# Graph message passing: edge MLP, destination window sums, node MLP, normalization

A Trainium2 kernel in Tile, and a series of changes to it. Each change is traced through the code, then its result is given.

The kernel cuts the edges into groups of 512 and takes two groups a step. For each group it gathers rows of `atab` (of `x` for the first two groups, which then go through `w1`) by source with indirect DMAs, transposes them on the Tensor engine into PSUM banks, and adds the destination terms by matmuls of `btab` rows with one-hot `oht` tiles. The Scalar engine evacuates the sum through a Relu into `h1`, `second_layer` makes `h2`, and `sums` multiplies by the one-hot `oh` tiles to add edges into 32-node windows, which are turned and added into `acc`. Node stages then run the node MLP and the normalization, and a conditional loop repeats groups whose destinations exceed their windows. Tile derives the semaphores and hands out slots of the pools `const`, `ld`, `wk` and `banks`.

## The inputs

The reference program's inputs, by name, type and shape:

~~~text
x: float32 [6250, 128]
src: int32 [100000]
dst: int32 [100000]
L0_gnn_Wm1: float32 [256, 256]
L0_gnn_bm1: float32 [256]
L0_gnn_Wm2: float32 [256, 256]
L0_gnn_bm2: float32 [256]
L0_gnn_Wm3: float32 [256, 128]
L0_gnn_bm3: float32 [128]
L0_gnn_Wn1: float32 [256, 256]
L0_gnn_bn1: float32 [256]
L0_gnn_Wn2: float32 [256, 128]
L0_gnn_bn2: float32 [128]
~~~

## The kernel

This version passes the check below. Parts that the changes do not touch are left out, as marked.

~~~python
import math
from contextlib import ExitStack
import concourse.bass as bass
import concourse.tile as tile
from concourse import mybir
from concourse.bass import ds
from concourse.masks import make_identity
from concourse._compat import with_exitstack
F32 = mybir.dt.float32
BF16 = mybir.dt.bfloat16
I32 = mybir.dt.int32
AF = mybir.ActivationFunctionType
ALU = mybir.AluOpType
AX = mybir.AxisListType
ENG = mybir.EngineType
PSUM = bass.MemoryType.PSUM
DRAM = bass.MemoryType.DRAM
P = 128
EPS = 1e-5
NONE = 16384
WN = 32
WB = 21
LATE = 6
QUADS = 42 - LATE
HALVES = 54 - LATE
PAIRS = 80 - LATE
XS = 1
B_FIRST = 4
B_EARLY = 8
B_FROM = 10
# ... lines 31 to 48 left out
):
    nc = tc.nc
    N, D = x.shape
    E = src.shape[0]
    H = wm1.shape[1]
    HC = H // P
    GT = 4
    GE = GT * P
    HE = 2 * P
    NG = -(-E // GE)
    NGF = E // GE
    LAST = E - NGF * GE
    LT = -(-LAST // P)
    NT = -(-N // P)
    NTF = N // P
    NPAD = NT * P
    NQ = 2 * WN
    R = NG // 2
    assert D == P and HC == 2 and NG == NGF + 1 and NG == 2 * R and R <= P and NG % 4 == 0
    assert E % 16 == 0 and (N - 1) + N // 16 * WB + WB < NONE
    assert LT == 2 and N < NONE and GT * WN == P and NTF % 4 == 0 and NT == NTF + 1 and B_EARLY % 4 == 0
    assert N - 1 + WB + 1 <= NPAD and 3 * WB + 1 == NQ
    assert QUADS % 2 == 0 and LATE % 2 == 0 and QUADS < HALVES < PAIRS < R - LATE and (PAIRS - QUADS) % 2 == 0
    NACC = N + WN
    LE = LATE * 2 * GE
    GL = NG - 2 * LATE
    assert (E - LE) % 16 == 0 and GL % 4 == 0
    REGIONS = ((0, QUADS, GT), (QUADS, PAIRS, 2), (PAIRS, R - LATE, 1), (R - LATE, R - 2, GT), (R - 2, R, 2))
    wide_of = [n for r0, r1, n in REGIONS for _ in range(2 * (r1 - r0))]
    unit_at, units = [], 0
    for g in range(NG):
        unit_at.append(units)
        units += GT // wide_of[g]
    const = ctx.enter_context(tc.tile_pool(name="const", bufs=1))
    dram = ctx.enter_context(tc.tile_pool(name="dram", bufs=1, space=DRAM))
    srcT = const.tile([P, NG, GT], I32, name="srcT")
    srcX = const.tile([P, 2 * XS, GT], I32, name="srcX")
    srcP = const.tile([P, 4, GT], I32, name="srcP")
    dloc = const.tile([P, NG, GT], F32, name="dloc")
    starts_i = const.tile([WN + 1, NG * GT], I32, name="starts_i")
    tilei, uniti = starts_i[0:1], starts_i[WN:WN + 1]
    morei = const.tile([1, NG], I32, name="morei")
    again_i = const.tile([1, 1], I32, name="again_i")
    RT = 2 * GT
    least = const.tile([R, RT], F32, name="least")
    ints = const.tile([R, RT + 2], I32, name="ints")
    x_sb = const.tile([P, NT, D], F32, name="x_sb")
    xT = const.tile([P, NT * P], F32, name="xT")
    acc = const.tile([P, HC + 1, NACC], F32, name="acc")
    atab = dram.tile([NT * P, H], F32, name="atab")
    btab = dram.tile([NPAD, 3, H], BF16, name="btab")
    reltab = dram.tile([2, NG, HE], BF16, name="reltab")
    dpad = dram.tile([NG * GE], I32, name="dpad")
    basetab = dram.tile([NG * GT], F32, name="basetab")
    idle = const.tile([P, HE], BF16, name="idle")
    nc.vector.memset(idle, 0.0)
    ident = const.tile([P, P], F32, name="ident")
    make_identity(nc, ident)
    iota_n = const.tile([P, 1, WN], F32, name="iota_n")
    nc.gpsimd.iota(iota_n, pattern=[[0, 1], [1, WN]], base=0, channel_multiplier=0,
                   allow_small_or_imprecise_dtypes=True)
    iota_b = const.tile([P, 1, WN], F32, name="iota_b")
    nc.vector.tensor_copy(iota_b, iota_n)
    nc.vector.memset(iota_b[:, :, WB:], 4.0 * NONE)
    row_i = const.tile([P, 1], I32, name="row_i")
    nc.gpsimd.iota(row_i, pattern=[[0, 1]], base=0, channel_multiplier=1)
    in_pairs = const.tile([R, 1], F32, name="in_pairs")
    in_quads = const.tile([R, 1], F32, name="in_quads")
    in_halves = const.tile([R, 1], F32, name="in_halves")
    late = const.tile([R, 1], F32, name="late")
    nc.vector.tensor_scalar(late, row_i[:R], float(R - LATE), None, op0=ALU.is_ge)
    for t, n in ((in_pairs, PAIRS), (in_quads, QUADS), (in_halves, HALVES)):
        nc.vector.tensor_scalar(t, row_i[:R], float(n), None, op0=ALU.is_lt)
        nc.vector.tensor_add(t, t, late)
    nc.vector.scalar_tensor_tensor(in_quads, row_i[:R], float(R - 2), in_quads, op0=ALU.is_lt, op1=ALU.mult)
    NB = 2 * P
    pieces = [(max(n0, WN), min(n0 + NB, N)) for n0 in range(0, N, NB)] + [(0, WN)]
    def due_row(n1):
        u = math.sqrt(n1 / N)
        return math.ceil((u + 5.5 * math.sqrt(u * (1 - u) / E)) * E / (2 * GE))
    assert due_row(WN) > LATE
    due = [min(due_row(n1), R) - LATE for _, n1 in pieces[:-1]] + [R]
    ended = const.tile([R, 1], F32, name="ended")
    nc.vector.memset(ended, 0.0)
    made = const.tile([R, 1], F32, name="made")
    nc.vector.tensor_scalar(made, row_i[:R], float(P), float(-P - WB - 1), op0=ALU.mult, op1=ALU.add)
    nc.vector.tensor_scalar(made, made, float(B_FIRST * P - WB - 1), float(N - 1), op0=ALU.max, op1=ALU.min)
    p_i = const.tile([P, 1], I32, name="p_i")
# ... lines 137 to 140 left out
    iota_p = const.tile([P, 1], F32, name="iota_p")
    past = const.tile([P, 1], F32, name="past")
# ... lines 143 to 145 left out
    row_of = const.tile([P, 1], F32, name="row_of")
# ... lines 147 to 152 left out
    eps = const.tile([P, 1], F32, name="eps")
    nc.vector.memset(eps, EPS)
    zero = const.tile([P, 1], F32, name="zero")
    nc.vector.memset(zero, 0.0)
    def load_rows(eng, t, edges):
        row = 2 * GE
        last = (E - LE) // row
        for r0, r1, e in ((0, last // 16 * 16, LE), (last // 16 * 16, last, LE + last // 16 * 16 * row), (R - LATE, R, 0)):
            eng.dma_start(t[r0:r1, :], edges[e:e + (r1 - r0) * row].rearrange("(r e) -> r e", e=row))
        eng.dma_start(t[last:last + 1, :E - LE - last * row], edges[LE + last * row:].rearrange("(r e) -> r e", r=1))
        assert last + 1 == R - LATE and 64 <= last
    w1 = const.tile([P, 2, H], F32, name="w1")
    w2 = const.tile([P, HC, H], F32, name="w2")
    w3 = const.tile([P, HC, D], F32, name="w3")
    b1 = const.tile([P, HC], F32, name="b1")
    b2 = const.tile([P, HC], F32, name="b2")
    nb2 = const.tile([P, 1, H], F32, name="nb2")
    b3 = const.tile([P, 1], F32, name="b3")
    b23 = const.tile([P, 1], F32, name="b23")
    bu1 = const.tile([P, HC], F32, name="bu1")
    wu1 = const.tile([P, 2, H], F32, name="wu1")
    wu2 = const.tile([P, HC, D], F32, name="wu2")
    bu2 = const.tile([P, 1, D], F32, name="bu2")
    x_flat = x_sb.rearrange("p t d -> p (t d)")
    NH = GT * (H + 1)
    h2s = [x_flat[:, k * NH:(k + 1) * NH].rearrange("p (j h) -> p j h", j=GT) for k in range(4)]
    SPARE = 4 * NH
# ... lines 180 to 183 left out
    def node_part(k, at, n):
        at = SPARE + k % 2 * 4 * NB + at * NB
        return x_flat[:, at:at + n * NB]
    acc_flat = acc.rearrange("p c n -> p (c n)")
    def scratch(at, n, p=P):
        return acc_flat[:p, at:at + n]
# ... lines 190 to 192 left out
    AT = 2 * NACC
    dst_f = scratch(AT + 5 * 2 * GE, 2 * GE, R).rearrange("r (s e) -> r s e", s=2)
    BT = 2 * GE * (XS + 1)
# ... lines 196 to 212 left out
    def b_terms(t0, pbt, bt, rest):
        for last in (False, True):
            b_term(t0, pbt, bt, rest, last)
    def row_of_table(ap, n, k):
        return ap[:, :n * k].rearrange("o (r k) -> o r k", k=k)
    def first_rows():
        with nc.allow_non_contiguous_dma(reason="a few numbers a row"):
            nc.sync.dma_start(row_of_table(tilei, R, RT), ints[:, :RT])
    def more_rows():
        with nc.allow_non_contiguous_dma(reason="a few numbers a row"):
            u = 0
            for r0, r1, n in REGIONS:
                k = RT // n
                nc.sync.dma_start(row_of_table(uniti[:, u:], r1 - r0, k), ints[r0:r1, 0:RT:n])
                u += (r1 - r0) * k
            assert u == units
            nc.sync.dma_start(row_of_table(morei, R, 2), ints[:, RT:])
            nc.sync.dma_start(basetab.rearrange("(r k) -> r k", k=RT), least)
    edge = ExitStack()
    ld = edge.enter_context(tc.tile_pool(name="ld", bufs=4, side="right"))
    halves = [slice(h * NQ, (h + 1) * NQ) for h in range(2)]
    def places(q):
        rb = ld.tile([P, 4, HE], BF16, name="places", bufs=2)
        for h, half in enumerate(halves):
            rows = reltab[h, 4 * q:4 * q + 4].rearrange("(o g) e -> o g e", o=1)
            nc.sync.dma_start(rb[half], rows.to_broadcast([NQ, 4, HE]))
        return rb
    with tc.tile_pool(name="prep", bufs=1) as prep, tc.tile_pool(name="pp", bufs=3, space=PSUM) as pp, tc.tile_pool(
        name="pb", bufs=5, space=PSUM
    ) as pb:
        src_i, dst_i = (scratch(AT + k * 2 * GE, 2 * GE, R).bitcast(I32) for k in range(2))
        real, src_f, rel = (scratch(AT + k * 2 * GE, 2 * GE, R) for k in (2, 3, 4))
        assert AT + 6 * 2 * GE <= 3 * NACC
        tail = (E - LE) % (2 * GE)
        HEAD = 2 * XS * GT
        src_h = prep.tile([HEAD, P], I32, name="src_h")
        src_hf = prep.tile([HEAD, P], F32, name="src_hf")
        nc.vector.memset(src_i[64:, tail:], 0)
        nc.vector.memset(dst_i[64:, tail:], NONE)
        with tc.high_priority():
            nc.scalar.dma_start(w1, wm1.rearrange("(k p) h -> p k h", p=P))
            xb = x[:NTF * P, :].rearrange("(b p i) d -> p b i d", p=P, i=4)
            for i0 in (0, 2):
# ... lines 256 to 259 left out
            for n in (4, 8, 8, 8, 8, 8):
# ... lines 261 to 264 left out
                if t == 16:
                    load_rows(nc.sync, dst_i, dst)
                elif t == 32:
                    load_rows(nc.sync, src_i, src)
            assert t == NTF
            nc.sync.dma_start(x_sb[:N - NTF * P, NTF, :], x[NTF * P:, :])
        with nc.allow_non_contiguous_dma(reason="a bias, one value a partition"):
            nc.scalar.dma_start(b1, bm1.rearrange("(c p) -> p c", p=P))
        nc.sync.dma_start(nb2[:, 0, :], bm2.rearrange("(o h) -> o h", o=1).to_broadcast([P, H]))
        nc.sync.dma_start(w2, wm2.rearrange("(k p) h -> p k h", p=P))
        nc.vector.memset(xT[:, N:], 0.0)
        most = prep.tile([R, RT], F32, name="most")
        span_i = prep.tile([R, RT], I32, name="span_i")
        more = prep.tile([R, 2, RT], F32, name="more")
        offs = prep.tile([R, 2, RT], F32, name="offs")
        first_of = prep.tile([R, RT], F32, name="first_of")
        worst = prep.tile([R, 2, 2], F32, name="worst")
        def by_tile(ap):
            return ap.rearrange("r (k e) -> r k e", e=P)
        def index_work():
# ... lines 285 to 292 left out
            nc.vector.tensor_sub(most, most, least)
            nc.vector.tensor_scalar(span_i, most, 5.0, 0.0, op0=ALU.subtract, op1=ALU.max)
            nc.vector.tensor_scalar(span_i, span_i, 4, None, op0=ALU.logical_shift_right)
            nc.vector.tensor_copy(more[:, 0], span_i)
            pair, quad = offs[:, 0], offs[:, 1]
# ... lines 298 to 303 left out
            nc.vector.tensor_sub(quad, quad, pair)
            nc.vector.tensor_scalar(quad, quad, in_quads, None, op0=ALU.mult)
            nc.vector.scalar_tensor_tensor(quad, pair, in_pairs, quad, op0=ALU.mult, op1=ALU.add)
            nc.vector.tensor_scalar(pair, pair, in_halves, None, op0=ALU.mult)
            nc.vector.tensor_sub(first_of, least, pair)
            yield
            nc.vector.tensor_tensor(by_tile(rel.bitcast(BF16)[:, :2 * GE]), by_tile(dst_i),
                                    first_of.rearrange("r (k o) -> r k o", o=1).to_broadcast([R, RT, P]),
                                    op=ALU.subtract)
            nc.sync.dma_start(reltab.rearrange("h (r s) e -> r s h e", s=2),
                              rel.bitcast(BF16)[:, :2 * GE].rearrange("r (s h e) -> r s h e", s=2, h=2))
            yield
            for s in range(2):
                nc.vector.tensor_copy(src_f[:, s * GE:(s + 1) * GE].rearrange("r (u q e) -> r u q e", u=GT, q=GT),
                                      src_i[:, s * GE:(s + 1) * GE].rearrange("r (q u e) -> r u q e", q=GT, u=GT))
            yield
            over = more[:, 1]
            nc.vector.tensor_add(over, most, quad)
            nc.vector.tensor_add(first_of, most, pair)
            nc.vector.scalar_tensor_tensor(over, over, float(WB - WN), first_of, op0=ALU.add, op1=ALU.max)
            nc.vector.tensor_scalar(over, over, float(WB - 1), None, op0=ALU.subtract)
            nc.vector.scalar_tensor_tensor(over, quad, -1.0, over, op0=ALU.mult, op1=ALU.max)
            nc.vector.scalar_tensor_tensor(over, pair, -1.0, over, op0=ALU.mult, op1=ALU.max)
            nc.vector.tensor_scalar(first_of, least, ended, -1.0, op0=ALU.subtract, op1=ALU.mult)
            nc.vector.tensor_tensor(over, over, first_of, op=ALU.max)
            nc.vector.scalar_tensor_tensor(first_of, most, 1.0 - WN, least, op0=ALU.add, op1=ALU.add)
            nc.vector.scalar_tensor_tensor(over, first_of, late, over, op0=ALU.mult, op1=ALU.max)
            nc.vector.tensor_reduce(worst, more.rearrange("r t (s j) -> r t s j", s=2), AX.X, ALU.max)
            nc.vector.tensor_scalar(worst[:, 1], worst[:, 1], 0.0, 1.0, op0=ALU.max, op1=ALU.min)
            nc.vector.tensor_copy(ints[:, :RT], least)
            nc.vector.scalar_tensor_tensor(ints[:, RT:], worst[:, 0], 1.0, worst[:, 1], op0=ALU.add, op1=ALU.mult)
# ... lines 335 to 347 left out
        BLOCKS = -(-NT // 4)
        a_rows = [scratch(NACC + k * GT * H, GT * H).rearrange("p (i h) -> p i h", i=GT) for k in range(NACC // (GT * H))]
        def heads():
            ph = pp.tile([P, HEAD], F32, name="ph", tag="pp")
            nc.tensor.transpose(ph, src_hf, ident[:HEAD, :HEAD])
            nc.vector.tensor_copy(srcX.rearrange("p g j -> p (g j)"), ph)
            for g in range(2 * XS):
                for j in range(GT):
                    nc.gpsimd.indirect_dma_start(
                        out=x_rows[g][:, j, :], out_offset=None, in_=x[:, :],
                        in_offset=bass.IndirectOffsetOnAxis(ap=srcX[:, g, j:j + 1], axis=0))
        def products(t0, m, k):
            pbt = pb.tile([P, 2, H], F32, name="pbt")
            for a in range(m):
                nc.tensor.matmul(pbt[:, a, :], xT[:, (t0 + a) * P:(t0 + a + 1) * P], w1[:, k, :],
                                 start=True, stop=True)
            return pbt
        def a_table(t0, copy, rows):
            m = min(2, NT - t0)
            copy(rows[:, t0 % 4:t0 % 4 + m], products(t0, m, 0)[:, :m])
        def a_store(t0, rows):
            m = min(4, NT - t0)
            nc.sync.dma_start(atab[t0 * P:(t0 + m) * P, :].rearrange("(p i) h -> p i h", p=P), rows[:, :m])
        def turn(t0):
            m = min(4, NT - t0)
            pt = pp.tile([P, 4, P], F32, name="pt", tag="pp")
            for i in range(m):
                n = min(P, N - (t0 + i) * P)
                nc.tensor.transpose(pt[:, i, :n], x_sb[:n, t0 + i, :], ident[:n, :n])
            w = min(m * P, N - t0 * P)
            cut = 2 * P if t0 == 0 else w
            for copy, a, b in ((nc.scalar.copy, 0, cut), (nc.vector.tensor_copy, cut, w)):
                if a < b:
                    copy(xT[:, t0 * P + a:t0 * P + b], pt.rearrange("p i n -> p (i n)")[:, a:b])
        def source_columns(s):
            ps = pp.tile([P, GT, R], F32, name="ps", tag="pp")
            for j in range(GT):
                nc.tensor.transpose(ps[:, j, :], src_f[:, s * GE + j * P:s * GE + (j + 1) * P], ident[:R, :R])
            nc.vector.tensor_copy(srcT.rearrange("p (r s) j -> p s j r", s=2)[:, s], ps)
        def x_turn(g):
            px, xt = pp.tile([P, GT * P], F32, name="px", tag="pp"), x_turned[g % 2]
            for j in range(GT):
                nc.tensor.transpose(px[:, j * P:(j + 1) * P], x_rows[g][:, j, :], ident)
            (nc.vector.tensor_copy if g % 2 else nc.scalar.copy)(xt, px)
            return xt
        busy = pp.tile([P, 2, HE], F32, name="busy", tag="pp")
# ... lines 394 to 401 left out
        for i in range(BLOCKS):
# ... lines 403 to 415 left out
            if BLOCKS - 7 <= i < BLOCKS - 5:
                t0, rest = (0, b_more) if i == BLOCKS - 7 else (2, b_last)
                early.append((t0, products(t0, 2, 1), b_first, rest))
                b_term(*early[-1], False)
            if i == BLOCKS - 5:
                first_places = places(0)
                for parts in early:
                    b_term(*parts, True)
        for _ in work:
            pass
        assert XS == 1 and B_FIRST == 4 and B_EARLY == 8
        xts = {g: x_turn(g) for g in range(2 * XS)}
        nc.vector.tensor_scalar(nb2, nb2, -1.0, None, op0=ALU.mult)
    def late_loads():
        nc.sync.dma_start(w3, wm3.rearrange("(k p) h -> p k h", p=P))
        nc.sync.dma_start(wu1, wn1.rearrange("(k p) h -> p k h", p=P))
        with nc.allow_non_contiguous_dma(reason="a bias, one value a partition"):
            nc.sync.dma_start(b2, bm2.rearrange("(c p) -> p c", p=P))
            nc.sync.dma_start(b3, bm3.rearrange("(c p) -> p c", p=P))
            nc.sync.dma_start(bu1, bn1.rearrange("(c p) -> p c", p=P))
        nc.sync.dma_start(wu2, wn2.rearrange("(k p) h -> p k h", p=P))
    with edge, tc.tile_pool(name="wk", bufs=2) as wk, tc.tile_pool(name="banks", bufs=8, space=PSUM) as banks:
        h2s.append(wk.tile([P, GT, H + 1], F32, name="h2_more", bufs=1))
        for t in h2s:
            nc.vector.memset(t[:, :, H:], 1.0)
        def bank():
            return banks.tile([P, 2, H], F32, name="bank")
        def flat_bank():
            return bank().rearrange("p t h -> p (t h)")
        def gather(idx):
            ag = ld.tile([P, GT, H], F32, name="rows")
            for j in range(GT):
                nc.gpsimd.indirect_dma_start(
                    out=ag[:, j, :], out_offset=None, in_=atab[:, :],
                    in_offset=bass.IndirectOffsetOnAxis(ap=idx[:, j:j + 1], axis=0))
            return ag
        def fetch(firsts, nk):
            bw = ld.tile([P, 2, H], BF16, name="terms", bufs=6)
            for j in range(0, len(firsts), 2 // nk):
                terms = btab[ds(firsts[j], WB + 1)].rearrange("n c h -> (n c) h")
                nc.sync.dma_start(bw[halves[j // 2], j % 2, :], terms[:NQ])
            return bw
        def hot_rows(rb):
            oht = wk.tile([P, 2, HE], BF16, name="oht")
            nc.vector.tensor_scalar(oht, rb, iota_p, None, op0=ALU.is_equal)
            return oht
        def hot_nodes(dl, ng, iota):
            oh = wk.tile([P, 2, GT, WN], F32, name="oh", bufs=6)
            nc.vector.tensor_tensor(oh[:, :ng].rearrange("p g j n -> p (g j) n"),
                                    iota.to_broadcast([P, ng * GT, WN]),
                                    dl.rearrange("p (j o) -> p j o", o=1).to_broadcast([P, ng * GT, WN]),
                                    op=ALU.is_equal)
            return oh
        quarters = [slice(q * WN, (q + 1) * WN) for q in range(GT)]
        def open_layers(ags, nts, xs=None):
            ph = [bank().rearrange("p g (c e) -> p g c e", c=HC) for _ in range(max(nts))]
            for i, nt in enumerate(nts):
                for c in range(HC):
                    if xs is not None:
                        for q in range(nt):
                            nc.tensor.matmul(ph[q][:, i, c], w1[:, 0, c * P:(c + 1) * P], xs[i][:, q * P:(q + 1) * P],
                                             start=(i == 0 and c == 0), stop=False, skip_group_check=True)
                        continue
                    for u in range(GT):
                        for q in range(nt):
                            nc.tensor.matmul(ph[q][:, i, c, u * WN:(u + 1) * WN],
                                             ags[i][quarters[q], u, c * P:(c + 1) * P],
                                             ident[quarters[q], quarters[q]], is_transpose=True,
                                             start=(i == 0 and c == 0 and u == 0), stop=False, skip_group_check=True)
            return ph
        def first_layer(ph, i, bw, oht, nt, nk):
            for c in range(HC):
                for k in range(2):
                    for h in range(nt // 2):
                        nc.tensor.matmul(ph[2 * h + k][:, i, c], bw[halves[h], k % nk, c * P:(c + 1) * P],
                                         oht[halves[h], k * P:(k + 1) * P], start=False, stop=True,
                                         skip_group_check=True)
            h1 = wk.tile([P, HC, GE], F32, name="h1", bufs=3)
            for q in range(nt):
                for c in range(HC):
                    nc.scalar.activation(h1[:, c, q * P:(q + 1) * P], ph[q][:, i, c], AF.Relu, bias=b1[:, c:c + 1])
            return h1
        def second_layer(h1, h2, nt):
            for j0 in range(0, nt, 2):
                ph2 = bank()
                for j in range(j0, j0 + 2):
                    for c in range(HC):
                        nc.tensor.matmul(ph2[:, j - j0, :], h1[:, c, j * P:(j + 1) * P],
                                         w2[:, c, :], start=(c == 0), stop=(c == HC - 1))
                nc.vector.tensor_tensor(h2[:, j0:j0 + 2, :H], ph2, nb2.to_broadcast([P, 2, H]), op=ALU.max)
                if j0 == 0:
                    add_some()
        def sums(banks):
            pgs = []
            for windows in banks:
                pg = flat_bank()
                for t in range(max(map(len, windows))):
                    for w, tiles in enumerate(windows):
                        oh, h2 = tiles[t]
                        nc.tensor.matmul(pg[w * WN:(w + 1) * WN, :H + 1], oh, h2, start=(t == 0),
                                         stop=(t == len(tiles) - 1), skip_group_check=True)
                pgs.append(pg)
            return pgs
        def part_of(pgs, nts):
            part = wk.tile([P, 2, H + 1], F32, name="part", bufs=1)
            for i, (pg, nt) in enumerate(zip(pgs, nts)):
                nc.scalar.copy(part[:nt * WN, i], pg[:nt * WN, :H + 1])
            return part
        def turned(part, nts):
            pts = [flat_bank()[:, :2 * (HC + 1) * NQ].rearrange("p (g c q) -> p g c q", g=2, q=NQ) for _ in range(2)]
            for i, nt in enumerate(nts):
                for c in range(HC + 1):
                    for h in range(nt // 2):
                        rows = (part[halves[h], i, c * P:(c + 1) * P] if c < HC
                                else part[halves[h], i, H:].to_broadcast([NQ, P]))
                        nc.tensor.matmul(pts[h][:, i, c, :], rows, ident[halves[h], halves[h]], is_transpose=True,
                                         start=True, stop=True, skip_group_check=True)
            return pts
        adds = []
        def add_up(pts, firsts, nts):
            for h in range(2):
                for i in range(len(nts)):
                    for j in range(2 * h, min(2 * h + 2, nts[i])):
                        k = j % 2 * WN
                        adds.append((acc[:, :, ds(firsts[i][j], WN)], pts[h][:, i, :, k:k + WN]))
        def add_some(n=GT):
            for window, pt in adds[:n]:
                nc.vector.tensor_add(window, window, pt)
            del adds[:n]
        def load_bases(ap, n, engine):
            _, firsts = nc.values_load_multi_w_load_instructions(
                ap[:, :n], engines=(engine,), min_val=0, max_val=N - 1,
                skip_runtime_bounds_check_because="the least of a window's destinations, or that "
                "and further windows, held to the nodes")
            return list(firsts)
        NP = NG // 2
        NTS = [LT if g == GL - 1 else GT for g in range(NG)]
        st = {}
        def nk_of(g):
            return 1 if g < 2 * HALVES or g >= GL else 2
        def make_hot(p):
            ohts[p] = hot_rows(rels[p // 2][:, 2 * (p % 2):2 * (p % 2) + 2])
            make_nodes(p)
        def make_nodes(p):
            ohs[p] = hot_nodes(dloc[:, 2 * p:2 * p + 2, :].rearrange("p g j -> p (g j)"), 2, iota_n)
        def units_of(g):
            q, n = g // 2, wide_of[g]
            tiles = [(ohs[q][:, g % 2, j, :], h2s[g % len(h2s)][:, j, :]) for j in range(NTS[g])]
            return [tiles[j:j + n] for j in range(0, NTS[g], n)]
        PIECE = -(-NACC // 8)
        clears = [acc[:, c, k * PIECE:min((k + 1) * PIECE, NACC)] for c in reversed(range(HC + 1)) for k in range(8)]
        def clear(n):
            for k in range(n):
                if k % 2:
                    nc.scalar.copy(clears[0], zero.to_broadcast(list(clears[0].shape)))
                else:
                    nc.vector.memset(clears[0], 0.0)
                clears.pop(0)
        def shape_of(k):
            n0, n1 = pieces[k]
            n = 1 if n1 == N or n1 - n0 == WN else 2
            return n1 - n0, n, (n1 - n0) // n
        def strided(ap, k):
            w, n, r = shape_of(k)
            return ap.rearrange("p (n i) -> p i n", i=n)
        def x_of(k):
            n0, n1 = pieces[k]
            if n1 == N:
                return xT[:, n0:n1]
            at = n0 // (2 * NB) * 2 * NB
            part = slice((n0 - at) // 4, (n1 - at) // 4)
            if n1 - n0 == WN:
                return xT[:, at:at + 2 * NB].rearrange("p (q n) -> p q n", q=4)[:, :, part]
            return xT[:, at:at + 2 * NB].rearrange("p (j i n) -> p i j n", j=2, i=2)[:, :, :, part]
        def rows_of(tab, k):
            n0, n1 = pieces[k]
            return tab[n0:n1, :].rearrange("(p i) d -> p i d", i=shape_of(k)[1])
        def node_stage(k, apart):
            n0, n1 = pieces[k]
            w, n, r = shape_of(k)
            xr = wk.tile([P, 2, D], F32, name="xr")
# ... lines 597 to 633 left out
            y = wk.tile([P, 2, D], F32, name="y")
            nc.vector.tensor_add(y[:r, :n], xr[:r, :n], pot[:r, :n])
            stats = wk.tile([P, 2, 6], F32, name="stats")
            mv = wk.tile([P, 2, 2], F32, name="mv")
# ... lines 638 to 640 left out
            sd = wk.tile([P, 2], F32, name="sd")
# ... lines 642 to 644 left out
            rs = wk.tile([P, 2], F32, name="rs")
            nc.vector.reciprocal(rs[:r, :n], sd[:r, :n])
            sh = wk.tile([P, 2], F32, name="sh")
# ... lines 648 to 652 left out
        def sources(g):
            return srcP[:, g % 4, :] if g > 4 and g % 2 else srcT[:, g, :]
        def pace(g):
            return srcP[:, g % 4, :], srcT[:, g, :]
# ... lines 657 to 662 left out
        B_STEPS = B_FROM + 2 * (NT - B_EARLY) + 2
# ... lines 664 to 671 left out
        def turn_sums(turning, at):
            if turning:
                part, gs, nws = turning
                firsts = [load_bases(uniti[0:1, unit_at[k]:unit_at[k] + n], n, ENG.DVE) for k, n in zip(gs, nws)]
                add_up(turned(part, nws), firsts, nws)
                if at > NG:
                    add_some(len(adds))
        def late_weights():
            late_loads()
            none = wk.tile([16, (NG * GE - E) // 16], I32, name="none", bufs=1)
            nc.vector.memset(none, NONE)
            for to, rows in ((dpad[E - LE:GL * GE], none), (dpad[:E - LE], dst[LE:]), (dpad[GL * GE:], dst[:LE])):
                nc.sync.dma_start(to.rearrange("(p e) -> p e", p=16),
                                  rows if rows is none else rows.rearrange("(p e) -> p e", p=16))
            nc.sync.dma_start(bu2[:, 0, :], bn2.rearrange("(o h) -> o h", o=1).to_broadcast([P, D]))
        def made_weights():
            most_more = wk.tile([1, 1], F32, name="most_more", bufs=1)
            nc.vector.tensor_reduce(most_more, morei, AX.X, ALU.max)
            nc.vector.tensor_scalar(again_i, most_more, 1.0, None, op0=ALU.min)
            pb3 = bank().rearrange("p t h -> p (t h)")[:, :1]
            for c in range(HC):
                nc.tensor.matmul(pb3, w3[:, c, :], b2[:, c:c + 1], start=(c == 0), stop=(c == HC - 1))
            nc.vector.tensor_add(b23, b3, pb3)
        turning = None
        rels[0] = first_places
        next_four, opened = [], []
        def first_step():
            opened[:] = open_layers(None, NTS[:2], [xts.pop(0), xts.pop(1)])
            ohts[0] = hot_rows(rels[0][:, :2])
            for h in range(2):
                pd = flat_bank()[:, :GT * R].rearrange("p (j r) -> p j r", j=GT)
                for j in range(GT):
                    nc.tensor.transpose(pd[:, j, :], dst_f[:, h, j * P:(j + 1) * P], ident[:R, :R])
                nc.scalar.copy(dloc.rearrange("p (r s) j -> p s j r", s=2)[:, h], pd)
            make_nodes(0)
            for t0, rest in zip(range(B_FIRST, B_EARLY, 2), (b_more, b_last)):
                pbt = bank()
                for a in range(2):
                    nc.tensor.matmul(pbt[:, a, :], xT[:, (t0 + a) * P:(t0 + a + 1) * P], w1[:, 1, :],
                                     start=True, stop=True)
                next_four.append((t0, pbt, b_next, rest))
        def next_rows():
            for last in (False, True):
                for parts in next_four:
                    b_term(*parts, last)
        def node_step(k):
            if k in begins:
                nodes.append(node_stage(begins[k], begins[k] + 2 < len(pieces)))
            nodes[:] = [stage for stage in nodes if next(stage, nodes) is not nodes]
        def job_of(k, turning):
            if k in jobs:
                gs = jobs.pop(k)
                units_now = [[w for i in ks for w in units_of(i)] for ks in gs]
                nws = [len(u) for u in units_now]
                pgs = sums(units_now)
                turning = turn_sums(turning, k)
                turning = part_of(pgs, nws), [ks[0] for ks in gs], nws
            return turning
        for g in range(-4, NG + 14, 2):
            for i in range(g + 4, min(g + 6, NG)):
                terms[i] = fetch(load_bases(tilei[0:1, i * GT:(i + 1) * GT], NTS[i], ENG.SP), nk_of(i))
            if g < -2:
                continue
            if (g + 2) % 4 == 0 and g + 6 < NG:
                rels[(g + 6) // 4] = places((g + 6) // 4)
            if g < 0:
                continue
            if g >= NG:
                turning = turn_sums(turning, g)
            if g == 0:
                first_step()
            if 0 < g < NG:
                opened[:] = open_layers([rows.pop(k) for k in (g, g + 1)], NTS[g:g + 2])
            for k in (g, g + 1):
                if k < NG:
                    s = st[k] = {}
                    s["h1"] = first_layer(opened, k % 2, terms.pop(k), ohts[k // 2][:, k % 2], NTS[k], nk_of(k))
                    if k == 0:
                        next_rows()
                    if k == 2:
                        nc.scalar.copy(*pace(5))
                    if 2 * XS <= k + 2 < NG:
                        rows[k + 2] = gather(sources(k + 2))
            if g + 2 < NG:
                make_hot(g // 2 + 1)
            if g < NG:
                turning = turn_sums(turning, g)
            for k in (g, g + 1):
                if k > NG + 1:
                    turning = turn_sums(turning, k)
                if 0 <= k - 1 < NG:
                    second_layer(st.pop(k - 1)["h1"], h2s[(k - 1) % len(h2s)], NTS[k - 1])
                if k < NG:
                    node_step(k)
                else:
                    turning = job_of(k, turning)
                if k % 2 == 0 and 2 <= k and k + 5 < NG:
                    nc.vector.tensor_copy(*pace(k + 5))
                if k >= NG:
# ... lines 771 to 777 left out
            t0 = B_EARLY + (g - B_FROM) // 2
            if g >= B_FROM and (g - B_FROM) % 4 == 0 and t0 < NT:
                pbt = bank()
                for a in range(min(2, NT - t0)):
                    nc.tensor.matmul(pbt[:, a, :], xT[:, (t0 + a) * P:(t0 + a + 1) * P], w1[:, 1, :],
                                     start=True, stop=True)
                b_terms(t0, pbt, b_rows, b_rest)
            if g == 18:
# ... lines 786 to 798 left out
        with tc.If(again > 0, preferred_fallthrough_block=True, label="again"):
            with tc.For_i(0, NG, 1) as g:
# ... lines 801 to 803 left out
                dcol = wk.tile([P, GT], I32, name="dcol", bufs=1)
                bcol = wk.tile([P, GT], F32, name="bcol", bufs=1)
                dl = wk.tile([P, GT], F32, name="dl", bufs=1)
                db = wk.tile([P, HE], I32, name="db", bufs=1)
                with nc.allow_non_contiguous_dma(reason="a destination a partition"):
                    nc.sync.dma_start(dcol, dpad[ds(g * GE, GE)].rearrange("(j p) -> p j", p=P))
                for h, half in enumerate(halves):
                    nc.sync.dma_start(db[half], dpad_row[:, ds(g * GE + h * HE, HE)].to_broadcast([NQ, HE]))
                nc.sync.dma_start(bcol, basetab.rearrange("(o t) -> o t", o=1)[:, ds(g * GT, GT)].to_broadcast([P, GT]))
                nc.vector.tensor_sub(dl, dcol, bcol)
                with tc.For_i(0, more, 1):
                    idx = wk.tile([P, GT], I32, name="idx")
                    nc.vector.tensor_copy(idx, srcT[:, ds(g, 1), :].rearrange("p o j -> p (o j)"))
                    pbc = wk.tile([P, 2], F32, name="pbc")
                    for h, half in enumerate(halves):
                        nc.vector.tensor_scalar(pbc[half], bcol[half, 2 * h:2 * h + 2], iota_p[half], None, op0=ALU.add)
                    ti = wk.tile([1, GT], I32, name="ti")
                    nc.vector.tensor_scalar_min(ti, tilei[0:1, ds(g * GT, GT)], float(N - 1))
                    ag, bw = gather(idx), fetch(load_bases(ti, GT, ENG.SP), 2)
                    oht = wk.tile([P, 2, HE], BF16, name="oht")
                    for k in range(2):
                        nc.vector.tensor_scalar(oht[:, 0, k * P:(k + 1) * P], db[:, k * P:(k + 1) * P], pbc[:, k:k + 1],
                                                None, op0=ALU.is_equal)
                    oh = hot_nodes(dl, 1, iota_b)
                    h1 = first_layer(open_layers([ag], [GT]), 0, bw, oht[:, 0], GT, 2)
                    second_layer(h1, h2s[0], GT)
                    part = part_of(sums([[[(oh[:, 0, j, :], h2s[0][:, j, :])] for j in range(GT)]]), [GT])
                    add_up(turned(part, [GT]), [load_bases(ti, GT, ENG.DVE)], [GT])
                    add_some()
                    for t, by in ((tilei[0:1, ds(g * GT, GT)], float(WB)), (bcol, float(WB)), (dl, -float(WB))):
                        nc.vector.tensor_scalar(t, t, by, None, op0=ALU.add)
            for k in range(len(pieces)):
                for _ in node_stage(k, False):
                    pass
_INS = ['x', 'src', 'dst', 'L0_gnn_Wm1', 'L0_gnn_bm1', 'L0_gnn_Wm2', 'L0_gnn_bm2', 'L0_gnn_Wm3',
        'L0_gnn_bm3', 'L0_gnn_Wn1', 'L0_gnn_bn1', 'L0_gnn_Wn2', 'L0_gnn_bn2']
_OUTS = [((6250, 128), 'float32')]
def kernel(**inputs):
    import numpy as _np
    import concourse.bacc as _bacc
    import concourse.tile as _tile
    from concourse import mybir as _mybir
    from concourse.bass_utils import run_bass_kernel_spmd as _run
    nc = _bacc.Bacc("TRN2", target_bir_lowering=False, num_devices=1)
    arrays, args = {}, []
    for name in _INS:
        a = _np.ascontiguousarray(inputs[name])
        arrays[f"in_{name}_dram"] = a
        args.append(nc.dram_tensor(f"in_{name}_dram", a.shape, _mybir.dt.from_np(a.dtype), kind="ExternalInput").ap())
    for i, (shape, dtype) in enumerate(_OUTS):
        dt = _mybir.dt.from_np(_np.dtype(dtype))
        args.append(nc.dram_tensor(f"out_{i}_dram", shape, dt, kind="ExternalOutput").ap())
# ... lines 856 to 861 left out
~~~

## The check

Each version is built for the chip and then run in the instruction-level simulator with its race detector on. The run must end, and the outputs must be finite and agree with the reference within bounds. A version can fail by a data race (a PSUM bank conflict among them), a semaphore race, a deadlock, NaN or inf, wrong values, a read of memory that it has not written, or a refusal by the build. The simulator fills memory that was never written with NaN and refuses most reads of bytes that still belong to an earlier tile. Tile gives a tile its slot at its first write; tiles of one tag take their slots in the order in which the code first writes them, while other ready work may be reordered; a deadlock over slots is found when the kernel is built.

## Change 1, to the kernel above

This one passes the check and is taken as given; some later changes start from it.

~~~diff
--- before.py
+++ after.py
@@ -84,7 +84,7 @@
     srcT = const.tile([P, NG, GT], I32, name="srcT")
     srcX = const.tile([P, 2 * XS, GT], I32, name="srcX")
     srcP = const.tile([P, 4, GT], I32, name="srcP")
-    dloc = const.tile([P, NG, GT], F32, name="dloc")
+    dloc = const.tile([P, NG, GT], BF16, name="dloc")
     starts_i = const.tile([WN + 1, NG * GT], I32, name="starts_i")
     tilei, uniti = starts_i[0:1], starts_i[WN:WN + 1]
     morei = const.tile([1, NG], I32, name="morei")
@@ -100,8 +100,6 @@
     reltab = dram.tile([2, NG, HE], BF16, name="reltab")
     dpad = dram.tile([NG * GE], I32, name="dpad")
     basetab = dram.tile([NG * GT], F32, name="basetab")
-    idle = const.tile([P, HE], BF16, name="idle")
-    nc.vector.memset(idle, 0.0)
     ident = const.tile([P, P], F32, name="ident")
     make_identity(nc, ident)
     iota_n = const.tile([P, 1, WN], F32, name="iota_n")
@@ -245,6 +243,8 @@
         assert AT + 6 * 2 * GE <= 3 * NACC
         tail = (E - LE) % (2 * GE)
         HEAD = 2 * XS * GT
+        idle = prep.tile([P, HE], BF16, name="idle")
+        nc.vector.memset(idle, 0.0)
         src_h = prep.tile([HEAD, P], I32, name="src_h")
         src_hf = prep.tile([HEAD, P], F32, name="src_hf")
         nc.vector.memset(src_i[64:, tail:], 0)
@@ -460,7 +460,7 @@
             nc.vector.tensor_scalar(oht, rb, iota_p, None, op0=ALU.is_equal)
             return oht
         def hot_nodes(dl, ng, iota):
-            oh = wk.tile([P, 2, GT, WN], F32, name="oh", bufs=6)
+            oh = wk.tile([P, 2, GT, WN], F32, name="oh", bufs=5)
             nc.vector.tensor_tensor(oh[:, :ng].rearrange("p g j n -> p (g j) n"),
                                     iota.to_broadcast([P, ng * GT, WN]),
                                     dl.rearrange("p (j o) -> p j o", o=1).to_broadcast([P, ng * GT, WN]),
@@ -490,11 +490,15 @@
                         nc.tensor.matmul(ph[2 * h + k][:, i, c], bw[halves[h], k % nk, c * P:(c + 1) * P],
                                          oht[halves[h], k * P:(k + 1) * P], start=False, stop=True,
                                          skip_group_check=True)
-            h1 = wk.tile([P, HC, GE], F32, name="h1", bufs=3)
-            for q in range(nt):
+        def first_relus(ph, nts):
+            n = len(nts)
+            h1 = wk.tile([P, HC, 2, GE], F32, name="h1")
+            for q in range(max(nts)):
                 for c in range(HC):
-                    nc.scalar.activation(h1[:, c, q * P:(q + 1) * P], ph[q][:, i, c], AF.Relu, bias=b1[:, c:c + 1])
-            return h1
+                    m = sum(q < nt for nt in nts)
+                    nc.scalar.activation(h1[:, c, :m, q * P:(q + 1) * P], ph[q][:, :m, c], AF.Relu,
+                                         bias=b1[:, c:c + 1])
+            return [h1[:, :, i] for i in range(n)]
         def second_layer(h1, h2, nt):
             for j0 in range(0, nt, 2):
                 ph2 = bank()
@@ -744,14 +748,15 @@
                 opened[:] = open_layers([rows.pop(k) for k in (g, g + 1)], NTS[g:g + 2])
             for k in (g, g + 1):
                 if k < NG:
-                    s = st[k] = {}
-                    s["h1"] = first_layer(opened, k % 2, terms.pop(k), ohts[k // 2][:, k % 2], NTS[k], nk_of(k))
+                    first_layer(opened, k % 2, terms.pop(k), ohts[k // 2][:, k % 2], NTS[k], nk_of(k))
                     if k == 0:
                         next_rows()
                     if k == 2:
                         nc.scalar.copy(*pace(5))
                     if 2 * XS <= k + 2 < NG:
                         rows[k + 2] = gather(sources(k + 2))
+            if g < NG:
+                st[g], st[g + 1] = first_relus(opened, NTS[g:g + 2])
             if g + 2 < NG:
                 make_hot(g // 2 + 1)
             if g < NG:
@@ -760,7 +765,7 @@
                 if k > NG + 1:
                     turning = turn_sums(turning, k)
                 if 0 <= k - 1 < NG:
-                    second_layer(st.pop(k - 1)["h1"], h2s[(k - 1) % len(h2s)], NTS[k - 1])
+                    second_layer(st.pop(k - 1), h2s[(k - 1) % len(h2s)], NTS[k - 1])
                 if k < NG:
                     node_step(k)
                 else:
@@ -825,7 +830,9 @@
                         nc.vector.tensor_scalar(oht[:, 0, k * P:(k + 1) * P], db[:, k * P:(k + 1) * P], pbc[:, k:k + 1],
                                                 None, op0=ALU.is_equal)
                     oh = hot_nodes(dl, 1, iota_b)
-                    h1 = first_layer(open_layers([ag], [GT]), 0, bw, oht[:, 0], GT, 2)
+                    ph = open_layers([ag], [GT])
+                    first_layer(ph, 0, bw, oht[:, 0], GT, 2)
+                    h1, = first_relus(ph, [GT])
                     second_layer(h1, h2s[0], GT)
                     part = part_of(sums([[[(oh[:, 0, j, :], h2s[0][:, j, :])] for j in range(GT)]]), [GT])
                     add_up(turned(part, [GT]), [load_bases(ti, GT, ENG.DVE)], [GT])
~~~

## Change 2, on top of change 1

~~~diff
--- before.py
+++ after.py
@@ -460,7 +460,7 @@
             nc.vector.tensor_scalar(oht, rb, iota_p, None, op0=ALU.is_equal)
             return oht
         def hot_nodes(dl, ng, iota):
-            oh = wk.tile([P, 2, GT, WN], F32, name="oh", bufs=5)
+            oh = wk.tile([P, 2, GT, WN], F32, name="oh", bufs=6)
             nc.vector.tensor_tensor(oh[:, :ng].rearrange("p g j n -> p (g j) n"),
                                     iota.to_broadcast([P, ng * GT, WN]),
                                     dl.rearrange("p (j o) -> p j o", o=1).to_broadcast([P, ng * GT, WN]),
~~~

The change gives the `oh` tiles in `hot_nodes` six buffers in `wk` rather than five. Two things are to be checked: whether `const`, `ld` and `wk` with the sixth `oh` buffer fit in a partition's SBUF, and whether each `oh` keeps its slot until the `sums` matmuls that read it through `ohs` are done.

One `oh` is [P, 2, GT, WN] in F32, 1,024 bytes in a partition, so the sixth buffer takes `wk` to about 36,300 bytes. With NG at the 256 that `R <= P` allows, the printed tiles of `const` come to about 147,600 and those of `ld` to 26,624. The sum is near 210,500 of about 212,800 usable bytes, so the printed tiles fit.

`make_hot(g // 2 + 1)` writes the `oh` of pair p in step 2p - 2, and `units_of` hands it to the `sums` matmuls together with `h2s[g % len(h2s)]`. Tile's release of a slot depends on all accessors of the tile, so no `oh` is refilled before those matmuls are done.

The write that needs the slot of pair p is now that of pair p + 6, in step 2p + 10, where it was that of pair p + 5, in step 2p + 8. The diff moves no line, so each write waits for a release one pair further back than before. No new wait arises that could close a circle, and the contents of each `oh` are unchanged.

Verdict: it passes the check.

Result: the version passed the check.

## Change 3, to the kernel above

~~~diff
--- before.py
+++ after.py
@@ -466,34 +466,36 @@
                                     dl.rearrange("p (j o) -> p j o", o=1).to_broadcast([P, ng * GT, WN]),
                                     op=ALU.is_equal)
             return oh
-        quarters = [slice(q * WN, (q + 1) * WN) for q in range(GT)]
-        def open_layers(ags, nts, xs=None):
-            ph = [bank().rearrange("p g (c e) -> p g c e", c=HC) for _ in range(max(nts))]
-            for i, nt in enumerate(nts):
-                for c in range(HC):
-                    if xs is not None:
-                        for q in range(nt):
-                            nc.tensor.matmul(ph[q][:, i, c], w1[:, 0, c * P:(c + 1) * P], xs[i][:, q * P:(q + 1) * P],
-                                             start=(i == 0 and c == 0), stop=False, skip_group_check=True)
-                        continue
-                    for u in range(GT):
-                        for q in range(nt):
-                            nc.tensor.matmul(ph[q][:, i, c, u * WN:(u + 1) * WN],
-                                             ags[i][quarters[q], u, c * P:(c + 1) * P],
-                                             ident[quarters[q], quarters[q]], is_transpose=True,
-                                             start=(i == 0 and c == 0 and u == 0), stop=False, skip_group_check=True)
+        def open_layer(ag, nt, xt=None):
+            nh = nt // 2
+            ph = [bank() for _ in range(nh)]
+            for c in range(HC):
+                if xt is not None:
+                    for h in range(nh):
+                        nc.tensor.matmul(ph[h][:, c, :], w1[:, 0, c * P:(c + 1) * P], xt[:, h * HE:(h + 1) * HE],
+                                         start=(c == 0), stop=False, skip_group_check=True)
+                    continue
+                for u in range(GT):
+                    for h in range(nh):
+                        nc.tensor.matmul(ph[h][:, c, u * NQ:(u + 1) * NQ], ag[halves[h], u, c * P:(c + 1) * P],
+                                         ident[halves[h], halves[h]], is_transpose=True,
+                                         start=(c == 0 and u == 0), stop=False, skip_group_check=True)
             return ph
-        def first_layer(ph, i, bw, oht, nt, nk):
+        def first_layer(ag, bw, oht, nt, nk, ph=None):
+            nh = nt // 2
+            if ph is None:
+                ph = open_layer(ag, nt)
+            n = HE // nk
             for c in range(HC):
-                for k in range(2):
-                    for h in range(nt // 2):
-                        nc.tensor.matmul(ph[2 * h + k][:, i, c], bw[halves[h], k % nk, c * P:(c + 1) * P],
-                                         oht[halves[h], k * P:(k + 1) * P], start=False, stop=True,
+                for k in range(nk):
+                    for h in range(nh):
+                        nc.tensor.matmul(ph[h][:, c, k * n:(k + 1) * n], bw[halves[h], k, c * P:(c + 1) * P],
+                                         oht[halves[h], k * n:(k + 1) * n], start=False, stop=True,
                                          skip_group_check=True)
             h1 = wk.tile([P, HC, GE], F32, name="h1", bufs=3)
-            for q in range(nt):
+            for h in range(nh):
                 for c in range(HC):
-                    nc.scalar.activation(h1[:, c, q * P:(q + 1) * P], ph[q][:, i, c], AF.Relu, bias=b1[:, c:c + 1])
+                    nc.scalar.activation(h1[:, c, h * HE:(h + 1) * HE], ph[h][:, c, :], AF.Relu, bias=b1[:, c:c + 1])
             return h1
         def second_layer(h1, h2, nt):
             for j0 in range(0, nt, 2):
@@ -694,9 +696,9 @@
             nc.vector.tensor_add(b23, b3, pb3)
         turning = None
         rels[0] = first_places
-        next_four, opened = [], []
+        next_four = []
         def first_step():
-            opened[:] = open_layers(None, NTS[:2], [xts.pop(0), xts.pop(1)])
+            xts[0] = open_layer(None, NTS[0], xts[0])
             ohts[0] = hot_rows(rels[0][:, :2])
             for h in range(2):
                 pd = flat_bank()[:, :GT * R].rearrange("p (j r) -> p j r", j=GT)
@@ -740,12 +742,13 @@
                 turning = turn_sums(turning, g)
             if g == 0:
                 first_step()
-            if 0 < g < NG:
-                opened[:] = open_layers([rows.pop(k) for k in (g, g + 1)], NTS[g:g + 2])
+            for k in (g, g + 1):
+                if 1 <= k < NG:
+                    xts[k] = open_layer(rows.pop(k, None), NTS[k], xts.get(k))
             for k in (g, g + 1):
                 if k < NG:
                     s = st[k] = {}
-                    s["h1"] = first_layer(opened, k % 2, terms.pop(k), ohts[k // 2][:, k % 2], NTS[k], nk_of(k))
+                    s["h1"] = first_layer(None, terms.pop(k), ohts[k // 2][:, k % 2], NTS[k], nk_of(k), xts.pop(k))
                     if k == 0:
                         next_rows()
                     if k == 2:
@@ -825,7 +828,7 @@
                         nc.vector.tensor_scalar(oht[:, 0, k * P:(k + 1) * P], db[:, k * P:(k + 1) * P], pbc[:, k:k + 1],
                                                 None, op0=ALU.is_equal)
                     oh = hot_nodes(dl, 1, iota_b)
-                    h1 = first_layer(open_layers([ag], [GT]), 0, bw, oht[:, 0], GT, 2)
+                    h1 = first_layer(ag, bw, oht[:, 0], GT, 2)
                     second_layer(h1, h2s[0], GT)
                     part = part_of(sums([[[(oh[:, 0, j, :], h2s[0][:, j, :])] for j in range(GT)]]), [GT])
                     add_up(turned(part, [GT]), [load_bases(ti, GT, ENG.DVE)], [GT])
~~~

The change replaces the paired `open_layers` by a per-group `open_layer`, which transposes gathered rows in 64-partition halves into one bank per half, and evacuates each half with one activation per `c`. Two things are to be checked: whether the edge order `index_work` gives `src_f` matches the columns the half transposes write, and whether the `start` flags in `open_layer` leave every column of `ph` correctly accumulated.

`src_f` is filled by `"r (q u e) -> r u q e"`, so `gather` puts edge 128q + 32u + e of a group on partition 32q + e, column u. `open_layer` transposes the 64 partitions `ag[halves[h], u, ...]` into columns `u * NQ` to `(u + 1) * NQ` of half h. Partition 64h + 32k + e holds edge 256h + 128k + 32u + e and lands in column 256h + 64u + 32k + e. The two agree only where u = 3k, which is (u, k) = (0, 0) and (3, 1).

`reltab` and `dloc` keep the natural order, so column c is taken for edge c. Columns 32 to 63 of a half, for instance, carry the sources of edges 128 to 159 of that half. Six of eight blocks in a half add one edge's source term to another edge's destination term, from group 2 on.

Each bank of `ph` gets one `start`, at its first write. By the Trainium skill's PSUM page that clears the bank's written bits; later transposes overwrite, and `first_layer` adds. The accumulation is sound, but the messages belong to mixed edges, so the output is wrong.

Verdict: it gives wrong values.

Result: the version gave wrong values.

~~~text
output 0 (6250, 128): relative error 3.478e-02 (under 2e-2 is asked for); farthest at (5562, 31): -0.9532544612884521 for -0.546253502368927
~~~

## Change 4, to the kernel above

~~~diff
--- before.py
+++ after.py
@@ -314,8 +314,8 @@
                               rel.bitcast(BF16)[:, :2 * GE].rearrange("r (s h e) -> r s h e", s=2, h=2))
             yield
             for s in range(2):
-                nc.vector.tensor_copy(src_f[:, s * GE:(s + 1) * GE].rearrange("r (u q e) -> r u q e", u=GT, q=GT),
-                                      src_i[:, s * GE:(s + 1) * GE].rearrange("r (q u e) -> r u q e", q=GT, u=GT))
+                nc.vector.tensor_copy(src_f[:, s * GE:(s + 1) * GE].rearrange("r (u h e) -> r u h e", u=GT, h=2),
+                                      src_i[:, s * GE:(s + 1) * GE].rearrange("r (h u e) -> r u h e", h=2, u=GT))
             yield
             over = more[:, 1]
             nc.vector.tensor_add(over, most, quad)
@@ -466,34 +466,36 @@
                                     dl.rearrange("p (j o) -> p j o", o=1).to_broadcast([P, ng * GT, WN]),
                                     op=ALU.is_equal)
             return oh
-        quarters = [slice(q * WN, (q + 1) * WN) for q in range(GT)]
-        def open_layers(ags, nts, xs=None):
-            ph = [bank().rearrange("p g (c e) -> p g c e", c=HC) for _ in range(max(nts))]
-            for i, nt in enumerate(nts):
-                for c in range(HC):
-                    if xs is not None:
-                        for q in range(nt):
-                            nc.tensor.matmul(ph[q][:, i, c], w1[:, 0, c * P:(c + 1) * P], xs[i][:, q * P:(q + 1) * P],
-                                             start=(i == 0 and c == 0), stop=False, skip_group_check=True)
-                        continue
-                    for u in range(GT):
-                        for q in range(nt):
-                            nc.tensor.matmul(ph[q][:, i, c, u * WN:(u + 1) * WN],
-                                             ags[i][quarters[q], u, c * P:(c + 1) * P],
-                                             ident[quarters[q], quarters[q]], is_transpose=True,
-                                             start=(i == 0 and c == 0 and u == 0), stop=False, skip_group_check=True)
+        def open_layer(ag, nt, xt=None):
+            nh = nt // 2
+            ph = [bank() for _ in range(nh)]
+            for c in range(HC):
+                if xt is not None:
+                    for h in range(nh):
+                        nc.tensor.matmul(ph[h][:, c, :], w1[:, 0, c * P:(c + 1) * P], xt[:, h * HE:(h + 1) * HE],
+                                         start=(c == 0), stop=False, skip_group_check=True)
+                    continue
+                for u in range(GT):
+                    for h in range(nh):
+                        nc.tensor.matmul(ph[h][:, c, u * NQ:(u + 1) * NQ], ag[halves[h], u, c * P:(c + 1) * P],
+                                         ident[halves[h], halves[h]], is_transpose=True,
+                                         start=(c == 0 and u == 0), stop=False, skip_group_check=True)
             return ph
-        def first_layer(ph, i, bw, oht, nt, nk):
+        def first_layer(ag, bw, oht, nt, nk, ph=None):
+            nh = nt // 2
+            if ph is None:
+                ph = open_layer(ag, nt)
+            n = HE // nk
             for c in range(HC):
-                for k in range(2):
-                    for h in range(nt // 2):
-                        nc.tensor.matmul(ph[2 * h + k][:, i, c], bw[halves[h], k % nk, c * P:(c + 1) * P],
-                                         oht[halves[h], k * P:(k + 1) * P], start=False, stop=True,
+                for k in range(nk):
+                    for h in range(nh):
+                        nc.tensor.matmul(ph[h][:, c, k * n:(k + 1) * n], bw[halves[h], k, c * P:(c + 1) * P],
+                                         oht[halves[h], k * n:(k + 1) * n], start=False, stop=True,
                                          skip_group_check=True)
             h1 = wk.tile([P, HC, GE], F32, name="h1", bufs=3)
-            for q in range(nt):
+            for h in range(nh):
                 for c in range(HC):
-                    nc.scalar.activation(h1[:, c, q * P:(q + 1) * P], ph[q][:, i, c], AF.Relu, bias=b1[:, c:c + 1])
+                    nc.scalar.activation(h1[:, c, h * HE:(h + 1) * HE], ph[h][:, c, :], AF.Relu, bias=b1[:, c:c + 1])
             return h1
         def second_layer(h1, h2, nt):
             for j0 in range(0, nt, 2):
@@ -694,9 +696,9 @@
             nc.vector.tensor_add(b23, b3, pb3)
         turning = None
         rels[0] = first_places
-        next_four, opened = [], []
+        next_four = []
         def first_step():
-            opened[:] = open_layers(None, NTS[:2], [xts.pop(0), xts.pop(1)])
+            xts[0] = open_layer(None, NTS[0], xts[0])
             ohts[0] = hot_rows(rels[0][:, :2])
             for h in range(2):
                 pd = flat_bank()[:, :GT * R].rearrange("p (j r) -> p j r", j=GT)
@@ -740,12 +742,13 @@
                 turning = turn_sums(turning, g)
             if g == 0:
                 first_step()
-            if 0 < g < NG:
-                opened[:] = open_layers([rows.pop(k) for k in (g, g + 1)], NTS[g:g + 2])
+            for k in (g, g + 1):
+                if 1 <= k < NG:
+                    xts[k] = open_layer(rows.pop(k, None), NTS[k], xts.get(k))
             for k in (g, g + 1):
                 if k < NG:
                     s = st[k] = {}
-                    s["h1"] = first_layer(opened, k % 2, terms.pop(k), ohts[k // 2][:, k % 2], NTS[k], nk_of(k))
+                    s["h1"] = first_layer(None, terms.pop(k), ohts[k // 2][:, k % 2], NTS[k], nk_of(k), xts.pop(k))
                     if k == 0:
                         next_rows()
                     if k == 2:
@@ -825,7 +828,7 @@
                         nc.vector.tensor_scalar(oht[:, 0, k * P:(k + 1) * P], db[:, k * P:(k + 1) * P], pbc[:, k:k + 1],
                                                 None, op0=ALU.is_equal)
                     oh = hot_nodes(dl, 1, iota_b)
-                    h1 = first_layer(open_layers([ag], [GT]), 0, bw, oht[:, 0], GT, 2)
+                    h1 = first_layer(ag, bw, oht[:, 0], GT, 2)
                     second_layer(h1, h2s[0], GT)
                     part = part_of(sums([[[(oh[:, 0, j, :], h2s[0][:, j, :])] for j in range(GT)]]), [GT])
                     add_up(turned(part, [GT]), [load_bases(ti, GT, ENG.DVE)], [GT])
~~~

The change opens each group separately with 64-partition half transposes in `open_layer`, one bank per half, and reorders `src_f` in `index_work` by halves instead of quarters. Two things are to be checked: whether each gathered edge lands in the `ph` column that its `oht` and `dloc` entries describe, and whether the `banks` tiles held at once in the first step can all obtain slots.

`src_f` is now filled by `"r (h u e) -> r u h e"` with e of 64, so position 128u + 64h + e holds edge 256h + 64u + e. `source_columns` turns that into partition 64h + e, column u, and `gather` follows it. `open_layer` transposes `ag[halves[h], u, ...]` into columns `u * NQ` to `(u + 1) * NQ` of bank h, so column 64u + e of half h is edge 256h + 64u + e. `reltab` is split as `(s h e)` and `dloc` is transposed by tiles of 128 edges, both in natural order, so each column meets its own `oht` and `dloc` entries. Bank h takes gathered rows and terms from `halves[h]` alone, and its first write carries `start`.

In the first step `open_layer` for group 0 takes two banks, the two `pd` tiles two, the two `pbt` tiles two, and `open_layer` for group 1 two. That is eight tiles for `bufs=8`, so none waits for another. The next bank is the `ph2` of group 0, and by then `nc.scalar.copy` into `dloc` and the Relus of `first_layer` free slots without needing any new bank. Each later step still opens at most four banks, as `open_layers` did.

Verdict: it passes the check.

Result: the version passed the check.

## Change 5, on top of change 4

~~~diff
--- before.py
+++ after.py
@@ -481,6 +481,20 @@
                                          ident[halves[h], halves[h]], is_transpose=True,
                                          start=(c == 0 and u == 0), stop=False, skip_group_check=True)
             return ph
+        def open_two(ags, nts):
+            phs = [[bank() for _ in range(nt // 2)] for nt in nts]
+            for c in range(HC):
+                for u in range(GT):
+                    for turn in range(2):
+                        for i, ag in enumerate(ags):
+                            for h in range(nts[i] // 2):
+                                k = (turn + i) % 2
+                                q = slice(h * NQ + k * WN, h * NQ + (k + 1) * WN)
+                                nc.tensor.matmul(phs[i][h][:, c, u * NQ + k * WN:u * NQ + (k + 1) * WN],
+                                                 ag[q, u, c * P:(c + 1) * P], ident[q, q], is_transpose=True,
+                                                 start=(c == 0 and u == 0 and turn == 0), stop=False,
+                                                 skip_group_check=True)
+            return phs
         def first_layer(ag, bw, oht, nt, nk, ph=None):
             nh = nt // 2
             if ph is None:
@@ -742,9 +756,11 @@
                 turning = turn_sums(turning, g)
             if g == 0:
                 first_step()
-            for k in (g, g + 1):
-                if 1 <= k < NG:
-                    xts[k] = open_layer(rows.pop(k, None), NTS[k], xts.get(k))
+            if g == 0:
+                xts[1] = open_layer(None, NTS[1], xts[1])
+            elif g < NG:
+                both = (g, g + 1)
+                xts.update(zip(both, open_two([rows.pop(k) for k in both], [NTS[k] for k in both])))
             for k in (g, g + 1):
                 if k < NG:
                     s = st[k] = {}
~~~

The change adds `open_two`, which opens both groups of a step with interleaved 32-partition transposes, and calls it for every step after the first. Two things are to be checked: whether each bank in `phs` receives its one `start` transpose before any other write to it, and whether the slices by `k` and `q` put every edge in the column that `first_layer` expects.

`phs` holds one bank for each group and half. At c = 0, u = 0, turn = 0 the inner loops write each bank once with `start=True`, and every other write to it comes later with `start=False`. The first place holds.

Rows `h * NQ + k * WN` onward go to columns `u * NQ + k * WN` onward of half h. Partition 64h + 32k + e of column u holds edge 256h + 64u + 32k + e under the half ordering of `src_f`, so every edge gets its own column, and the second place holds too.

What decides is which rows feed one bank. In step 2, bank `phs[0][0]` is written in turn 0 from partitions 0 to 31 and in turn 1 from partitions 32 to 63. Both outputs cover all 128 partitions. Between them stand three transposes into the other three banks and nothing that makes the second write wait for the first. The Trainium skill's PSUM page says that two Tensor engine writes from different row tiles of one tiling mode collide in one bank and quadrant, and that software must order them. Spacing by `(turn + i) % 2` is no ordering, so the two writes race.

Verdict: it fails with a data race.

Result: the version failed with a data race.

~~~text
PsumBankConflict: PSUM bank conflict (core 0): PE WRITE(bank_762) and the earlier PE WRITE(bank_762) both use PSUM bank 0, partitions 0-31, and nothing orders them: the earlier instruction is PE instruction #200 and engine PE is only synchronized with PE instructions through #183. PSUM collision: two Tensor Engine matmuls from different row tiles (stationary operands at SBUF partitions 0 and 32, tiling mode 32x128) write the same PSUM bank quadrant (partitions 0-127 and 0-127) without ordering. The PE array runs different row tiles of one tiling mode concurrently; on trn2 this is NRT error 1004 (PSUM_COLLISION) at 4 or more fp32 columns per matmul and silently wrong sums at 1-2 columns. Order the two with a semaphore wait, or put them on different banks. (neuron-cc's scheduler fences such pairs, in a pass concourse does not run; Tile serializes the accesses to each PSUM bank.)
[cut]
~~~

## Change 6, on top of change 1

~~~diff
--- before.py
+++ after.py
@@ -495,8 +495,8 @@
             h1 = wk.tile([P, HC, 2, GE], F32, name="h1")
             for q in range(max(nts)):
                 for c in range(HC):
-                    m = sum(q < nt for nt in nts)
-                    nc.scalar.activation(h1[:, c, :m, q * P:(q + 1) * P], ph[q][:, :m, c], AF.Relu,
+                    g0 = sum(q >= nt for nt in nts)
+                    nc.scalar.activation(h1[:, c, g0:n, q * P:(q + 1) * P], ph[q][:, g0:n, c], AF.Relu,
                                          bias=b1[:, c:c + 1])
             return [h1[:, :, i] for i in range(n)]
         def second_layer(h1, h2, nt):
~~~

The change makes each activation in `first_relus` cover groups `g0` to `n`, where `g0` counts the groups without a tile `q`, instead of the first `m` groups. Two things are to be checked: whether the range `g0:n` selects the groups that have tile `q` when `nts` is unequal, and whether every part of `h1` that `second_layer` reads has been written.

`NTS` gives LT = 2 tiles only to group `GL - 1`, and `GL % 4 == 0` makes that group the second of its pair, so in step GL - 2 `nts` is [4, 2]. For q of 0 and 1, `g0` is 0 and both groups are taken. For q = 2 only the second group satisfies `q >= nt`, so `g0` is 1 and `g0:n` selects the second group, the one without tile 2.

`open_layers` writes `ph[q][:, i, c]` only for `q in range(nt)`, and `first_layer` reaches only `h in range(nt // 2)`. The second group's columns 256 to 511 of `ph[2]` and `ph[3]` are never written by this tile. The eight `banks` slots have been in use since the first step, so those bytes still belong to an earlier bank. The activation at q = 2, c = 0 reads the first half of those in `ph[2]` and breaks there.

A second fault follows: columns 256 to 511 of the first group's `h1` stay unwritten, and `second_layer` reads them with j of 2 and 3. That call comes after `first_relus` in the same step, so the activation's read is met first.

Verdict: it reads memory that it has not written, or goes out of bounds.

Result: the version read memory that it had not written, or went out of bounds.

~~~text
RuntimeError: Attempt to read data for psum tensor bank_20280 (id: 1058) accessed memory that's potentially conflicting with
  - bank_20214 (line 442, id: 1051)
~~~
